# A change to a kernel

A Trainium2 kernel in raw Bass. Each change is traced through the code before it is run; then its result is given, and at the end why.

## The inputs

From the reference program:

~~~python
kernel_name = 'mk_dlrm_tower_d1_rec_r8_0800b3'
~~~

The reference program's inputs, by name, type and shape:

~~~text
r_dense_t: float32 [512, 256]
ids: int32 [512, 26]
tbl_0: float32 [1250, 64]
tbl_1: float32 [12500, 64]
tbl_2: float32 [12500, 64]
tbl_3: float32 [1250, 64]
tbl_4: float32 [1000, 64]
tbl_5: float32 [1000, 64]
tbl_6: float32 [12500, 64]
tbl_7: float32 [1250, 64]
tbl_8: float32 [1250, 64]
tbl_9: float32 [1250, 64]
tbl_10: float32 [1000, 64]
tbl_11: float32 [12500, 64]
tbl_12: float32 [1000, 64]
tbl_13: float32 [1000, 64]
tbl_14: float32 [1000, 64]
tbl_15: float32 [125000, 64]
tbl_16: float32 [1250, 64]
tbl_17: float32 [125000, 64]
tbl_18: float32 [1250, 64]
tbl_19: float32 [125000, 64]
tbl_20: float32 [12500, 64]
tbl_21: float32 [12500, 64]
tbl_22: float32 [1000, 64]
tbl_23: float32 [1000, 64]
tbl_24: float32 [12500, 64]
tbl_25: float32 [1000, 64]
W_top1: float32 [768, 512]
b_top1: float32 [512]
W_top2: float32 [512, 256]
b_top2: float32 [256]
W_top3: float32 [256, 1]
L0_rec_Wd: float32 [128, 256]
L0_rec_gd: float32 [128]
L0_rec_bd: float32 [128]
L0_rec_Ws: float32 [128, 64]
L0_rec_gs: float32 [128]
L0_rec_bs: float32 [128]
L0_rec_Wsi: float32 [32, 26]
L0_rec_gsi: float32 [32]
L0_rec_bsi: float32 [32]
L0_rec_Wl: float32 [512, 528]
L0_rec_gl: float32 [512]
L0_rec_bl: float32 [512]
~~~

## The kernel

This version passes the check below. Parts that the changes do not touch are left out, as marked.

~~~python
import numpy as np
import concourse.bass as bass
from concourse import mybir
from contextlib import ExitStack
BATCH = 512
N_SP = 26
D_SP = 64
E = 128
PROJ = 32
D_DENSE = 256
MAXD = 512
DIMS = 384
# ... lines 13 to 19 stand in the diff
CHUNKS = 4
EX = HALF // CHUNKS
SLOTS = 2 * EX // 4
COLS = EX * PROJ
LAST_OF = [((EX * (m + 1)) * N_SP - 1) // P for m in range(CHUNKS)]
PAIRS = [list(range(0 if m == 0 else LAST_OF[m - 1] + 1, LAST_OF[m] + 1)) for m in range(CHUNKS)]
NEEDS = [list(range(EX * m * N_SP // P, LAST_OF[m] + 1)) for m in range(CHUNKS)]
FIRST_EX = [P * g // N_SP for g in range(GROUPS)]
SPAN = max((P * g + P - 1) // N_SP - FIRST_EX[g] + 1 for g in range(GROUPS))
PAIR_CHUNKS = PROJ // 2 * PROJ // P
EXTRA = 2 + 2 * PROJ
GRAM = 2 + PROJ
DUP = PROJ // 2
ZB = 2 + (GRAM + DUP) * PROJ
def feature_pairs():
    k = 1 + np.arange(PAIR_CHUNKS)[:, None, None] * 4 + np.arange(4)[None, :, None]
    first = np.broadcast_to(np.arange(PROJ)[None, None, :], (PAIR_CHUNKS, 4, PROJ))
    return first.reshape(PAIR_CHUNKS, P), ((first + k) % PROJ).reshape(PAIR_CHUNKS, P), \
        np.broadcast_to(k, first.shape).reshape(PAIR_CHUNKS, P)
def example_order():
    order = np.zeros(P, np.int64)
    for b in range(P):
# ... lines 42 to 48 stand in the diff
    ctx = ExitStack()
    with ctx:
        def sb(name, shape, dt=F32):
            return ctx.enter_context(nc.sbuf_tensor(name, shape, dt))
        def bank(name, cols=512):
            return ctx.enter_context(nc.psum_tensor(name, [P, cols], F32))
        def sem(name):
            return ctx.enter_context(nc.semaphore(name))
# ... lines 57 to 78 stand in the diff
        bl = part(B, b_at, 3)
        b1 = part(B, b_at, HT)
        b2 = part(B, b_at, H2 // P)
        w3 = part(B, b_at, H2 // P)
        gb = part(B, b_at, 4 * PAIR_CHUNKS).rearrange("p (w c) -> p w c", w=4)
        gb_x = part(B, b_at, 2)[0:PROJ, :]
        hot = part(B, b_at, 3 * PAIR_CHUNKS * EXTRA).rearrange("p (w c n) -> p w c n", w=3, c=PAIR_CHUNKS)
        hot_x = part(B, b_at, 2 * EXTRA)[0:PROJ, :].rearrange("p (w n) -> p w n", w=2)
        ones = sb("ones", [P, P])
        quad = sb("quad", [P, P])
        wsc = sb("wsc", [P, P])
        ws_g = sb("ws_g", [D_SP + 1, E])
        proj = sb("proj", [P, GROUPS, SPAN, PROJ])
        wsi_c = sb("wsi_c", [N_SP, PROJ])
# ... lines 93 to 104 left out
        w2 = sb("w2", [P, HT, H2])
        bias1 = sb("bias1", [P, HT])
        bias_row = sb("bias_row", [1, H1])
        dn = sb("dn", [P, 2, BATCH])
        wd = sb("wd", [P, 2, E])
# ... lines 110 to 112 left out
        h1_dense = sb("h1_dense", [P, HT, BATCH])
        rows_t = sb("rows_t", [P, 4, P])
        prod = sb("prod", [P, 4, 2, D_SP])
# ... lines 116 to 118 left out
        mix = sb("mix", [D_SP + 1, 2, EX, PROJ])
# ... lines 120 to 122 left out
        y_inv = sb("y_inv", [P, 2 * EX])
        tok = sb("tok", [P, 2, 2 * EX, GRAM])
        grams = sb("grams", [P, GRAM, CHUNKS * SLOTS])
# ... lines 126 to 132 stand in the diff
        z_inv = sb("z_inv", [P, P])
        h1_pre = sb("h1_pre", [P, HT, P])
        h1 = sb("h1", [P, HT, P])
        h2 = sb("h2", [P, H2 // P, P])
        y_sb = sb("y_sb", [1, BATCH])
        p_rt = bank("p_rt")
        p_q = bank("p_q")
        p_mix = bank("p_mix")
        p_y = bank("p_y", 1024)
        p_g = bank("p_g")
        p_a = bank("p_a")
# ... lines 144 to 151 stand in the diff
            "bias_done")
        wsi_ready, wsc_ready, quad_ready, wd_ready, proj_ready, bs_ready, select_ready, x_ready = sems(
            "wsi_ready", "wsc_ready", "quad_ready", "wd_ready", "proj_ready", "bs_ready", "select_ready", "x_ready")
        dense_done, dense_out, pair_means, extra_mean, pairs_ready, wf_ready, bias_ready, top_ready = sems(
            "dense_done", "dense_out", "pair_means", "extra_mean", "pairs_ready", "wf_ready", "bias_ready", "top_ready")
        bias_out, bias_turned, share_ready = sems("bias_out", "bias_turned", "share_ready")
        gathered = sems(*[f"gathered{m}" for m in range(CHUNKS)])
        rt_done, rt_out, q_done, prod_done, q_red, q_rooted, q_inverted, rows_scaled, mix_done, mix_out = sems(
            "rt_done", "rt_out", "q_done", "prod_done", "q_red", "q_rooted", "q_inverted", "rows_scaled",
            "mix_done", "mix_out")
        y_done, y_squared, y_red, y_rooted, y_inverted, tok_made, x_put, gram_done, gram_out = sems(
            "y_done", "y_squared", "y_red", "y_rooted", "y_inverted", "tok_made", "x_put", "gram_done", "gram_out")
        z_turned, zb_made, zt_done, zt_out, zc_done, zc_out, z_squared, z_summed, zvar_done, z_rooted = sems(
            "z_turned", "zb_made", "zt_done", "zt_out", "zc_done", "zc_out", "z_squared", "z_summed", "zvar_done",
            "z_rooted")
        z_inverted, h1_done, h1_scaled, h1_summed, h1_out, h2_done, h2_out, out_done, out_put, stored = sems(
            "z_inverted", "h1_done", "h1_scaled", "h1_summed", "h1_out", "h2_done", "h2_out", "out_done", "out_put",
            "stored")
        block = ctx.enter_context(nc.Block())
        def back(t, m, k):
            return (t, m - k) if k <= m else (t - 1, m - k + CHUNKS)
        def real(t, m=0):
            return not isinstance(t, int) or 0 <= t < TILES
        def n(t, m=0):
            return CHUNKS * t + m + 1
# ... lines 177 to 185 stand in the diff
            return (lo - EX * m) * PROJ, (hi - EX * m) * PROJ, lo - FIRST_EX[g], hi - FIRST_EX[g]
# ... lines 187 to 195 stand in the diff
            sp.dma_start(wx[:, :], w_dense_token).then_inc(wp_in, 16)
            sp.wait_ge(gathered[0], 32 * len(PAIRS[0]))
            for k in range(3):
                sp.dma_start(w1[:, k, :], w_top1[:, k, :]).then_inc(w1_in, 16)
            for k in range(HT // 2):
                sp.dma_start(w2[:, 2 * k:2 * k + 2, :], w_top2[:, 2 * k:2 * k + 2, :]).then_inc(w2_in, 16)
            sp.wait_ge(out_put, TILES)
            sp.dma_start(out, y_sb[:, :]).then_inc(stored, 16)
            sp.wait_ge(stored, 16)
        @block.gpsimd
        def _(pool):
            pool.wait_ge(ids_in, 16)
            pool.tensor_tensor(idx[:, :, :], ids_sb[:, 0:TILES, :],
                               ids_sb[:, TILES:TILES + 1, :].broadcast_to([P, TILES, 2 * GROUPS]), ALU.add)\
                .then_inc(idx_made, 1)
            pool.wait_ge(idx_made, 1)
            for t in range(TILES):
                for m in range(CHUNKS):
                    if t:
                        pool.wait_ge(mix_done, n(t - 1, min(m + 1, CHUNKS - 1)))
                    for g in PAIRS[m]:
                        for half in range(2):
                            c = half * GROUPS + g
                            pool.indirect_dma_start(
                                out=rows[:, g, half, :], out_offset=None, in_=table,
                                in_offset=bass.IndirectOffsetOnAxis(ap=idx[:, t, c:c + 1], axis=0))\
                                .then_inc(gathered[m], 16)
        @block.tensor
        def _(pe):
# ... lines 225 to 243 stand in the diff
                at = {0: p_y[:, 0:BATCH], 1: p_y[:, BATCH:2 * BATCH], 2: p_g[:, :], 3: p_b[:, :]}[h]
                pe.wait_ge(w1_d_in, 16)
                if h == 3:
                    pe.wait_ge(x_rooted, 1)
                for k in range(2):
                    mm = pe.matmul(at, w1_d[:, k, h * P:(h + 1) * P], dn[:, k, :], start=(k == 0), stop=(k == 1))
                mm.then_inc(dense_done, 1)
            def extra_weights(chunks):
                pe.wait_ge(select_ready, 1)
                pe.wait_ge(bias_ready, 1)
                pe.wait_ge(wp_in, 32)
                for c in chunks:
                    pe.matmul(p_b[0:EXTRA, :], m_sel[:, c, :], wp[:, c, :], start=(c == 0), stop=False)
                if PAIR_CHUNKS - 1 in chunks:
                    pe.matmul(p_b[0:EXTRA, :], m_x[:, :], wx[:, :], start=False, stop=True).then_inc(extra_done, 1)
            def top_bias():
                pe.wait_ge(dense_out, HT)
                pe.wait_ge(b_in, 16)
                pe.wait_ge(w1_in, 48)
                for k in range(3):
                    mm = pe.matmul(p_b[0:1, :], bl[:, k:k + 1], w1[:, k, :], start=(k == 0), stop=(k == 2))
                mm.then_inc(bias_done, 1)
            def turn_bias():
                pe.wait_ge(bias_out, 1)
                for h in range(HT):
                    mm = pe.matmul(p_b[:, h * P:(h + 1) * P], bias_row[:, h * P:(h + 1) * P], ones[0:1, :],
                                   start=True, stop=True)
                mm.then_inc(bias_turned, 1)
            def transpose_rows(t, m):
                pe.wait_ge(gathered[m], 32 * len(PAIRS[m]) * (t + 1))
                for i, g in enumerate(PAIRS[m]):
                    mm = pe.transpose(p_rt[:, i * P:(i + 1) * P],
                                      rows[:, g, :, :].rearrange("p h d -> p (h d)"), ident)
                mm.then_inc(rt_done, 1)
            def quad_rows(t, m):
                pe.wait_ge(rt_out, n(t, m))
                for i in range(len(PAIRS[m])):
                    mm = pe.matmul(p_q[:, i * P:(i + 1) * P], rows_t[:, i, :], quad[:, :], start=True, stop=True)
                mm.then_inc(q_done, 1)
            def mix_tables(t, m):
                pe.wait_ge(rows_scaled, n(t, m))
                for i, g in enumerate(NEEDS[m]):
                    lo, hi, j0, j1 = chunk_cols(g, m)
                    mm = pe.matmul(p_mix[:, lo:hi], rows[:, g, :, :].rearrange("p h d -> p (h d)"),
                                   proj[:, g, j0:j1, :], start=(i == 0), stop=(i == len(NEEDS[m]) - 1),
                                   skip_group_check=True)
                mm.then_inc(mix_done, 1)
            def widen(t, m):
                for half in range(2):
                    pe.wait_ge(mix_out, 2 * n(t, m) - 1 + half)
                    free_after(pe, tok_made, 2 * n(t, m) - 3 + half)
                    pe.matmul(p_y[:, half * COLS:(half + 1) * COLS], ws_g[:, :],
                              mix[:, half, :, :].rearrange("p b q -> p (b q)"), start=True, stop=True)\
                        .then_inc(y_done, 1)
            def token_products(t, m):
                pe.wait_ge(tok_made, 2 * n(t, m))
                pe.wait_ge(x_put, n(t, m))
                free_after(pe, gram_out, n(t, m) - 1)
                for b in range(2 * EX):
                    j, s = b % 4, (EX // 4) * (b // EX) + b % EX // 4
                    mm = pe.matmul(p_g[32 * j:32 * j + 32, s * GRAM:(s + 1) * GRAM], tok[:, m % 2, b, 2:GRAM],
# ... lines 305 to 311 stand in the diff
                pe.transpose(to_b[0:EXTRA, 0:P], zb[:, 0:EXTRA], ident)
                pe.matmul(to_b[0:1, 0:P], ones[:, 0:1], xt[:, bass.ds(t * P, P)], start=True, stop=True)
# ... lines 314 to 343 stand in the diff
                        mm = pe.matmul(to_b[:, o * P:(o + 1) * P], w2[:, k, o * P:(o + 1) * P], h1[:, k, :],
# ... lines 345 to 351 stand in the diff
                mm.then_inc(out_done, 1)
            def step(t, m):
                before, third = back(t, m, 1), back(t, m, 3)
                if real(t):
                    transpose_rows(t, m)
                if m == 0 and isinstance(t, int) and t == 0:
                    dense_share(2)
                if m == 1 and real(t - 2):
                    feature_variance(t - 2)
                if real(*before):
                    mix_tables(*before)
                if m == 0 and real(t - 2):
                    interact(t - 2)
                if m == 2 and real(t - 2):
                    top2(t - 2)
                if real(t):
                    quad_rows(t, m)
                if m == 3 and real(t - 1):
                    turn_features(t - 1)
                if real(*third):
                    token_products(*third)
                if m == 1 and real(t - 2):
                    top1(t - 2)
                if m == 2 and real(t - 2):
                    top3(t - 2)
# ... lines 377 to 382 stand in the diff
            dense_share(1)
            step(0, 0)
            dense_share(3)
            pe.wait_ge(dense_out, 2)
            step(0, 1)
            top_bias()
            pe.wait_ge(proj_ready, 2)
            step(0, 2)
            turn_bias()
            extra_weights([0, 1])
            step(0, 3)
            extra_weights([2, 3])
            step(1, 0)
            step(1, 1)
            step(1, 2)
            pe.wait_ge(x_ready, TILES)
            pe.wait_ge(wf_ready, 1)
            step(1, 3)
            pe.wait_ge(pairs_ready, PAIR_CHUNKS)
            pe.wait_ge(top_ready, 3)
            pe.wait_ge(w2_in, 32)
            with pe.Fori(2, TILES) as t:
# ... lines 405 to 429 stand in the diff
            act.wait_ge(x_var, 1)
            act.activation(x_std[:, :], p_b[:, :], ACT.Sqrt, bias=eps).then_inc(x_rooted, 1)
            def rows_out(t, m):
                act.wait_ge(rt_done, n(t, m))
                w = len(PAIRS[m]) * P
                act.activation(rows_t[:, 0:len(PAIRS[m]), :], p_rt[:, 0:w], ACT.Copy).then_inc(rt_out, 1)
            def mix_move(t, m):
                act.wait_ge(mix_done, n(t, m))
                for half in range(2):
                    act.activation(mix[0:D_SP, half, :, :].rearrange("p b q -> p (b q)"),
                                   p_mix[half * D_SP:(half + 1) * D_SP, :], ACT.Copy).then_inc(mix_out, 1)
            def row_root(t, m):
                act.wait_ge(q_red, n(t, m))
                k = len(PAIRS[m])
                act.activation(q_std[:, 0:k, :], q_var[:, 0:k, :], ACT.Sqrt, bias=eps).then_inc(q_rooted, 1)
            def gram_move(t, m):
                if m == 0:
                    free_after(act, zb_made, t)
                act.wait_ge(gram_done, n(t, m))
                act.activation(grams[:, :, m * SLOTS:(m + 1) * SLOTS].rearrange("p c s -> p s c"),
                               p_g[:, 0:SLOTS * GRAM].rearrange("p (s c) -> p s c", c=GRAM),
                               ACT.Copy).then_inc(gram_out, 1)
# ... lines 452 to 462 left out
            def token_root(t, m):
                act.wait_ge(y_red, 2 * n(t, m))
                act.activation(y_std[:, :], y_var[:, :], ACT.Sqrt, bias=eps).then_inc(y_rooted, 1)
            def dense_move(h):
                act.wait_ge(dense_done, h + 1)
                at = {0: p_y[:, 0:BATCH], 1: p_y[:, BATCH:2 * BATCH], 2: p_g[:, :], 3: p_b[:, :]}[h]
                act.activation(h1_dense[:, h, :], at, ACT.Copy).then_inc(dense_out, 1)
            def centre_extra():
                act.wait_ge(extra_mean, 1)
                act.activation(wf[:, :], p_b[0:EXTRA, :], ACT.Identity, bias=less_mean_x).then_inc(wf_ready, 1)
            def scale_pairs(c):
                act.wait_ge(pair_means, 1)
                act.wait_ge(extra_done, 1)
                act.activation(wp[:, c, :], wp[:, c, :], ACT.Identity, bias=less_mean[:, c:c + 1],
                               scale=aa[:, c:c + 1]).then_inc(pairs_ready, 1)
            def bias_move():
                act.wait_ge(bias_done, 1)
                act.activation(bias_row[:, :], p_b[0:1, :], ACT.Copy).then_inc(bias_out, 1)
            def add_bias(h):
                act.wait_ge(bias_ready, 1)
                act.activation(h1_dense[:, h, :], h1_dense[:, h, :], ACT.Identity, bias=bias1[:, h:h + 1])\
                    .then_inc(share_ready, 1)
            def scale_top(k):
# ... lines 486 to 519 stand in the diff
                if m == 0 and isinstance(t, int) and t == 0:
                    dense_move(2)
                if m == 1 and real(t - 2):
                    feature_root(t - 2)
                if real(*second):
                    token_root(*second)
                if real(*before):
                    mix_move(*before)
                if m == 0 and real(t - 2):
                    interactions_out(t - 2)
                if m == 2 and real(t - 2):
# ... lines 531 to 536 stand in the diff
                    gram_move(*third)
                if m == 2 and real(t - 2):
                    outputs(t - 2)
                if between:
                    between()
                if real(*before):
                    put_dense_token(*before)
                    square(*before)
                if m == 1 and real(t - 2):
                    relu1(t - 2)
            dense_move(0)
            dense_move(1)
# ... lines 549 to 560 stand in the diff
            t, u = TILES - 1, TILES - 2
            token_root(t, 2)
            mix_move(t, 3)
            gram_move(t, 1)
            put_dense_token(t, 3)
# ... lines 566 to 579 stand in the diff
            outputs(t)
        @block.vector
        def _(dve):
# ... lines 583 to 586 left out
                dve.wait_ge(dve_step, steps[0])
            dve.memset(ones[:, :], 1.0).then_inc(ones_made, 1)
# ... lines 589 to 608 stand in the diff
                                   ALU.subtract))
            def make_proj(g0, g1):
                wide = [P, g1 - g0, SPAN, PROJ]
                dve.tensor_tensor(proj[:, g0:g1, :, :], wsi_rows[:, g0:g1, :].unsqueeze(2).broadcast_to(wide),
                                  own[:, g0:g1, :].unsqueeze(3).broadcast_to(wide), ALU.mult).then_inc(proj_ready, 1)
            make_proj(0, LAST_OF[0] + 1)
            dve.wait_ge(ws_ws, 1)
            dve.tensor_tensor(quad[:, :], p_mix[:, 0:P], same_half, ALU.mult).then_inc(quad_ready, 1)
            dve.tensor_copy(ws_g[D_SP:D_SP + 1, :], bs_row)
            dve.wait_ge(col_sums, 1)
            for half in range(2):
                i = dve.tensor_copy(mix[D_SP:D_SP + 1, half, :, :],
                                    p_q[D_SP:D_SP + 1, 0:PROJ].unsqueeze(1).broadcast_to([1, EX, PROJ]))
            i.then_inc(bs_ready, 1)
            def dense_token(t):
                at = slice(t * P, (t + 1) * P)
                dve.wait_ge(x_rooted, 1)
                done(dve.reciprocal(xt[:, at], x_std[:, at]))
                done(dve.tensor_tensor(xt[:, at], xt[:, at], p_a[:, at], ALU.mult))
                dve.tensor_scalar(xt[:, at], xt[:, at], gd, bd, ALU.mult, ALU.add).then_inc(x_ready, 1)
            def selectors():
                dve.wait_ge(b_in, 16)
# ... lines 631 to 640 left out
                dve.scalar_tensor_tensor(out=m_x[:, :], in0=hot_x[:, 1, :], scalar=gb_x[:, 1:2], in1=m_x[:, :],
                                         op0=ALU.mult, op1=ALU.add).then_inc(select_ready, 1)
            def pair_sums(chunks):
                dve.wait_ge(wp_in, 32)
                for c in chunks:
                    i = dve.tensor_reduce(row_sum[:, c:c + 1], wp[:, c, :], AX.X, ALU.add)
                if PAIR_CHUNKS - 1 in chunks:
                    done(i)
                    dve.scalar_tensor_tensor(out=less_mean, in0=row_sum, scalar=-1.0 / MAXD, in1=aa, op0=ALU.mult,
                                             op1=ALU.mult).then_inc(pair_means, 1)
            def extra_sums():
                dve.wait_ge(extra_done, 1)
                done(dve.tensor_reduce(row_sum_x, p_b[0:EXTRA, :], AX.X, ALU.add))
                dve.tensor_scalar(less_mean_x, row_sum_x, -1.0 / MAXD, None, ALU.mult).then_inc(extra_mean, 1)
# ... lines 655 to 658 left out
            def scale_rows(t, m):
# ... lines 660 to 662 left out
                dve.tensor_tensor(prod[:, 0:k, :, :], p_q[:, 0:k * P].rearrange("p (g h d) -> p g h d", h=2, d=D_SP),
                                  here, ALU.mult).then_inc(prod_done, 1)
# ... lines 665 to 669 left out
                dve.tensor_tensor(here, here, q_inv[:, 0:k, :].unsqueeze(3).broadcast_to([P, k, 2, D_SP]),
                                  ALU.mult).then_inc(rows_scaled, 1)
# ... lines 672 to 677 left out
            def make_tokens(t, m):
# ... lines 679 to 682 left out
                for half in range(2):
                    b = slice(half * EX, (half + 1) * EX)
                    dve.tensor_tensor(tok[:, m % 2, b, 2:GRAM],
                                      p_y[:, half * COLS:(half + 1) * COLS].rearrange("p (b q) -> p b q", q=PROJ),
                                      y_inv[:, b].unsqueeze(2).broadcast_to([P, EX, PROJ]), ALU.mult)\
                        .then_inc(tok_made, 1)
            def features(t):
                dve.wait_ge(gram_out, n(t, CHUNKS - 1))
                free_after(dve, zt_done, t)
                dve.transpose(zb[:, 2:2 + GRAM * PROJ], grams[:, :, :].rearrange("p c s -> p (c s)"))\
                    .then_inc(z_turned, 1)
                dve.wait_ge(z_turned, 2 * t + 1)
                at = 2 + GRAM * PROJ
                dve.tensor_copy(zb[:, at:at + DUP * PROJ], zb[:, 2 + 2 * PROJ:2 + (2 + DUP) * PROJ])\
                    .then_inc(z_turned, 1)
                dve.wait_ge(z_turned, 2 * t + 2)
                base = zb[:, EXTRA + PROJ:EXTRA + PROJ + 1]
                diagonals = bass.AP(base.tensor, base.offset, [base.ap[0], [PROJ, PROJ // 2], [PROJ + 1, PROJ]])
                dve.tensor_copy(zp[:, :].rearrange("p (k q) -> p k q", q=PROJ), diagonals).then_inc(zb_made, 1)
            def sum_squares(t):
                dve.wait_ge(z_squared, t + 1)
                dve.tensor_reduce(z_sum[:, :], z_sq[:, :, :].rearrange("p o b -> p b o"), AX.X, ALU.add)\
                    .then_inc(z_summed, 1)
            def invert_deviation(t):
# ... lines 707 to 713 stand in the diff
                dve.tensor_tensor(h1_pre[:, :, :], to[:, :].rearrange("p (h b) -> p h b", h=HT),
                                  z_inv[:, :].unsqueeze(1).broadcast_to([P, HT, P]), ALU.mult).then_inc(h1_scaled, 1)
# ... lines 716 to 718 left out
            def step(t, m, between=None):
                before, second = (back(t, m, k) for k in (1, 2))
                if real(*second):
                    make_tokens(*second)
                if m == 1 and real(t - 2):
                    invert_deviation(t - 2)
                if real(t):
                    scale_rows(t, m)
                if m == 0 and real(t - 2):
                    sum_squares(t - 2)
                if m == 1 and real(t - 2):
                    first_layer(t - 2)
                if m == 2 and real(t - 1):
                    features(t - 1)
                if between:
                    between()
                if real(*before):
# ... lines 736 to 752 stand in the diff
                    step(t, m)
            t, u = TILES - 1, TILES - 2
# ... lines 755 to 765 stand in the diff
    import concourse.bacc as bacc
    from concourse.bass_utils import run_bass_kernel_spmd
    x = {k: np.asarray(v) for k, v in inputs.items()}
    tables = [x[f"tbl_{k}"] for k in range(N_SP)]
    table = np.concatenate(tables, axis=0)
    starts = np.cumsum([0] + [t.shape[0] for t in tables[:-1]]).astype(np.int32)
    def cols(*parts):
        out = []
        for p in parts:
            p = np.asarray(p, np.float32).reshape(p.shape[0], -1)
            out.append(np.concatenate([p, np.zeros((P - p.shape[0], p.shape[1]), np.float32)]))
        return np.ascontiguousarray(np.concatenate(out, axis=1))
    def halves(v, k):
        return v.reshape(k, P).T
    flat = np.arange(GROUPS * P).reshape(GROUPS, P)
    of_table, of_example = flat % N_SP, flat // N_SP
    offsets = np.tile(starts[of_table].T, (1, 2))
    ids = x["ids"].reshape(TILES, 2 * GROUPS, P).transpose(2, 0, 1)
    ids = np.ascontiguousarray(np.concatenate([ids, offsets[:, None, :]], axis=1)).astype(np.int32)
    wsi, ws = x["L0_rec_Wsi"], x["L0_rec_Ws"]
# ... lines 786 to 795 stand in the diff
    wl_t = x["L0_rec_Wl"].T
    w_pairs = wl_t[i * (i - 1) // 2 + j]
    w_pairs[twice] = 0
    w_pairs = np.ascontiguousarray(w_pairs.transpose(1, 0, 2))
    tok = np.arange(PROJ) + 1
    w_dense_token = np.ascontiguousarray(wl_t[tok * (tok - 1) // 2])
    gsi, bsi = x["L0_rec_gsi"], x["L0_rec_bsi"]
    gb = np.stack([gsi[first], gsi[second], bsi[first], bsi[second]]).transpose(2, 0, 1)
    hot = np.zeros((P, 3, PAIR_CHUNKS, EXTRA), np.float32)
    for c in range(PAIR_CHUNKS):
        hot[np.arange(P), 0, c, 2 + PROJ + first[c]] = 1
        hot[np.arange(P), 1, c, 2 + PROJ + second[c]] = 1
        hot[:, 2, c, 1] = E
    hot_x = np.zeros((PROJ, 2, EXTRA), np.float32)
    hot_x[np.arange(PROJ), 0, 2 + np.arange(PROJ)] = 1
    hot_x[:, 1, 0] = 1
    setup_b = cols(x["L0_rec_gd"][:, None], x["L0_rec_bd"][:, None], halves(x["L0_rec_gl"][:DIMS], 3),
                   halves(x["L0_rec_bl"][:DIMS], 3), halves(x["b_top1"], H1 // P), halves(x["b_top2"], H2 // P),
                   halves(x["W_top3"][:, 0], H2 // P), gb, np.stack([gsi, bsi], axis=1), hot, hot_x)
    w1 = x["W_top1"]
    w1, w1_dense = (w.reshape(-1, P, H1).transpose(1, 0, 2) for w in (w1[:DIMS], w1[MAXD:]))
    w2 = x["W_top2"].reshape(H1 // P, P, H2).transpose(1, 0, 2)
# ... lines 818 to 824 stand in the diff
    args = [nc.dram_tensor(k, v.shape, mybir.dt.from_np(v.dtype), kind="ExternalInput").ap()
            for k, v in arrays.items()]
    out = nc.dram_tensor("out_y", (1, BATCH), mybir.dt.float32, kind="ExternalOutput").ap()
    dlrm_tower(nc, *args, out)
    r = run_bass_kernel_spmd(nc, [arrays], core_ids=[0])
    y = r.results[0]["out_y"].reshape(TILES, P)
    got = np.zeros((TILES, P), np.float32)
    got[:, order] = y
    return got.reshape(BATCH, 1)
~~~

## The check

Each version is built for the chip and then run in the instruction-level simulator with its race detector on. The run must end, and the outputs must be finite and agree with the reference within bounds. A version can fail by a data race, a semaphore race, a deadlock, NaN or inf, wrong values, a read of memory that it has not written, or a refusal by the build. The simulator fills memory that was never written with NaN and refuses most reads of bytes that still belong to an earlier tile.

## Change 1, to the kernel above

~~~diff
--- before.py
+++ after.py
@@ -13,7 +13,7 @@
 H1, H2 = 512, 256
 EPS = 1e-5
 P = 128
-WAKE = 10
+WAKE = 8
 TILES = BATCH // P
 HALF = P // 2
 GROUPS = HALF * N_SP // P
@@ -42,7 +42,7 @@
         half, m, i = b // HALF, b % HALF // EX, b % EX
         order[32 * (i % 4) + SLOTS * m + (EX // 4) * half + i // 4] = b
     return order
-def dlrm_tower(nc, table, ids, setup_a, setup_b, w_pairs, w_dense_token, w_top1, w_top1_dense, w_top2, dense, w_dense, out):
+def dlrm_tower(nc, table, ids, first, setup_a, setup_b, w_pairs, w_dense_token, w_top1, w_top1_dense, w_top2, dense, w_dense, out):
     F32, I32 = mybir.dt.float32, mybir.dt.int32
     ALU, ACT, AX = mybir.AluOpType, mybir.ActivationFunctionType, mybir.AxisListType
     HT = H1 // P
@@ -57,22 +57,23 @@
         ids_sb = sb("ids_sb", [P, TILES + 1, 2 * GROUPS], I32)
         idx = sb("idx", [P, TILES, 2 * GROUPS], I32)
         rows = sb("rows", [P, GROUPS, 2, D_SP])
+        F = sb("first_sb", [P, first.shape[1]])
         A = sb("setup_a_sb", [P, setup_a.shape[1]])
         B = sb("setup_b_sb", [P, setup_b.shape[1]])
-        a_at, b_at = [0], [0]
+        f_at, a_at, b_at = [0], [0], [0]
         def part(of, at, n):
             at[0] += n
             return of[:, at[0] - n:at[0]]
+        centre = part(F, f_at, P)
+        ws2 = part(F, f_at, P)
+        wsi_t = part(F, f_at, PROJ)[0:N_SP, :]
+        eps = part(F, f_at, 1)
         ident = part(A, a_at, P)
-        centre = part(A, a_at, P)
         same_half = part(A, a_at, P)
-        ws2 = part(A, a_at, P)
         gs_row = part(A, a_at, E)
         wsi_rows = part(A, a_at, GROUPS * PROJ).rearrange("p (g q) -> p g q", g=GROUPS)
         own = part(A, a_at, GROUPS * SPAN).rearrange("p (g j) -> p g j", g=GROUPS)
-        wsi_t = part(A, a_at, PROJ)[0:N_SP, :]
         bs_row = part(A, a_at, E)[D_SP:D_SP + 1, :]
-        eps = part(A, a_at, 1)
         gd = part(B, b_at, 1)
         bd = part(B, b_at, 1)
         gl = part(B, b_at, 3)
@@ -126,7 +127,8 @@
         zb = sb("zb", [P, ZB])
         zp = sb("zp", [P, PAIR_CHUNKS * P])
         zt = sb("zt", [P, PAIR_CHUNKS + 1, P])
-        zc = sb("zc", [P, 4, P])
+        zc_loop = sb("zc", [P, 4, P])
+        zc_last = sb("zc_last", [P, 4, P])
         z_sq = sb("z_sq", [P, 4, P])
         z_sum = sb("z_sum", [P, P])
         z_std = sb("z_std", [P, P])
@@ -144,8 +146,8 @@
         p_b = bank("p_b")
         def sems(*names):
             return [ctx.enter_context(nc.semaphore(name)) for name in names]
-        ids_in, a_in, b_in, wp_in, w1_in, w1_d_in, w2_in, dn_in = sems(
-            "ids_in", "a_in", "b_in", "wp_in", "w1_in", "w1_d_in", "w2_in", "dn_in")
+        ids_in, first_in, a_in, b_in, wp_in, w1_in, w1_d_in, w2_in, wd_in, dn_in = sems(
+            "ids_in", "first_in", "a_in", "b_in", "wp_in", "w1_in", "w1_d_in", "w2_in", "wd_in", "dn_in")
         ones_made, tok_ones_made, dve_step, idx_made = sems("ones_made", "tok_ones_made", "dve_step", "idx_made")
         ws_centred, col_sums, ws_ws, x_proj, x_var, x_squared, x_rooted, extra_done, bias_done = sems(
             "ws_centred", "col_sums", "ws_ws", "x_proj", "x_var", "x_squared", "x_rooted", "extra_done",
@@ -177,9 +179,9 @@
         def free_after(eng, sem, count):
             if not isinstance(count, int) or count > 0:
                 eng.wait_ge(sem, count)
-        def banks(t):
+        def places(t):
             last = isinstance(t, int) and t == TILES - 1
-            return (p_mix, p_rt) if last else (p_a, p_b)
+            return (p_mix, p_rt, zc_last) if last else (p_a, p_b, zc_loop)
         def chunk_cols(g, m):
             lo = max(FIRST_EX[g], EX * m)
             hi = min((P * g + P - 1) // N_SP, EX * m + EX - 1) + 1
@@ -187,9 +189,10 @@
         @block.sync
         def _(sp):
             sp.dma_start(ids_sb[:, :, :], ids).then_inc(ids_in, 16)
+            sp.dma_start(F[:, :], first).then_inc(first_in, 16)
+            sp.dma_start(wd[:, :, :], w_dense).then_inc(wd_in, 16)
+            sp.dma_start(dn[:, :, :], dense).then_inc(dn_in, 16)
             sp.dma_start(A[:, :], setup_a).then_inc(a_in, 16)
-            sp.dma_start(wd[:, :, :], w_dense).then_inc(dn_in, 16)
-            sp.dma_start(dn[:, :, :], dense).then_inc(dn_in, 16)
             sp.dma_start(w1_d[:, :, :], w_top1_dense).then_inc(w1_d_in, 16)
             sp.dma_start(B[:, :], setup_b).then_inc(b_in, 16)
             sp.dma_start(wp[:, :, :], w_pairs).then_inc(wp_in, 16)
@@ -225,19 +228,19 @@
             pe.wait_ge(ones_made, 1)
             for _ in range(WAKE):
                 pe.matmul(p_b[:, 0:P], ones[:, :], ones[:, :], start=True, stop=True)
-            pe.wait_ge(a_in, 16)
+            pe.wait_ge(first_in, 16)
             pe.matmul(p_rt[:, 0:P], centre, ws2, start=True, stop=True)
             pe.matmul(p_rt[:, P:2 * P], ws2, centre, start=True, stop=True).then_inc(ws_centred, 1)
             pe.wait_ge(wsi_ready, 1)
             pe.matmul(p_q[D_SP:D_SP + 1, 0:PROJ], ones[0:N_SP, 0:1], wsi_c[:, :], start=True, stop=True)\
                 .then_inc(col_sums, 1)
-            pe.wait_ge(wsc_ready, 1)
-            pe.matmul(p_mix[:, 0:P], wsc[:, :], wsc[:, :], start=True, stop=True).then_inc(ws_ws, 1)
             pe.wait_ge(wd_ready, 1)
-            pe.wait_ge(dn_in, 32)
+            pe.wait_ge(dn_in, 16)
             for k in range(2):
                 mm = pe.matmul(p_a[:, :], wd[:, k, :], dn[:, k, :], start=(k == 0), stop=(k == 1))
             mm.then_inc(x_proj, 1)
+            pe.wait_ge(wsc_ready, 1)
+            pe.matmul(p_mix[:, 0:P], wsc[:, :], wsc[:, :], start=True, stop=True).then_inc(ws_ws, 1)
             pe.wait_ge(x_squared, 1)
             pe.matmul(p_b[:, :], ones[:, :], x_sq[:, :], start=True, stop=True).then_inc(x_var, 1)
             def dense_share(h):
@@ -305,7 +308,7 @@
                                    tok[:, m % 2, b, :], start=True, stop=True)
                 mm.then_inc(gram_done, 1)
             def turn_features(t):
-                to, to_b = banks(t)
+                to, to_b, _ = places(t)
                 pe.wait_ge(zb_made, t + 1)
                 if to is p_a:
                     free_after(pe, out_put, t)
@@ -314,30 +317,32 @@
                 for c in range(PAIR_CHUNKS):
                     mm = pe.transpose(to[:, c * P:(c + 1) * P], zp[:, c * P:(c + 1) * P], ident)
                 mm.then_inc(zt_done, 1)
-            def interact(t):
-                to, _ = banks(t)
+            def interact(t, blocks=range(4)):
+                to, _, _ = places(t)
                 pe.wait_ge(zt_out, t + 1)
-                for o in range(4):
+                for o in blocks:
                     for c in range(PAIR_CHUNKS):
                         pe.matmul(to[:, o * P:(o + 1) * P], wp[:, c, o * P:(o + 1) * P], zt[:, c, :],
                                   start=(c == 0), stop=False)
                     mm = pe.matmul(to[:, o * P:(o + 1) * P], wf[:, o * P:(o + 1) * P],
                                    zt[0:EXTRA, PAIR_CHUNKS, :], start=False, stop=True)
-                mm.then_inc(zc_done, 1)
+                if 3 in blocks:
+                    mm.then_inc(zc_done, 1)
             def feature_variance(t):
-                _, to_b = banks(t)
+                _, to_b, _ = places(t)
                 pe.wait_ge(z_summed, t + 1)
                 pe.matmul(to_b[:, 0:P], ones[:, :], z_sum[:, :], start=True, stop=True).then_inc(zvar_done, 1)
-            def top1(t):
-                to, _ = banks(t)
+            def top1(t, blocks=range(HT)):
+                to, _, zc = places(t)
                 pe.wait_ge(zc_out, t + 1)
-                for h in range(HT):
+                for h in blocks:
                     for k in range(3):
                         mm = pe.matmul(to[:, h * P:(h + 1) * P], w1[:, k, h * P:(h + 1) * P], zc[:, k, :],
                                        start=(k == 0), stop=(k == 2))
-                mm.then_inc(h1_done, 1)
+                if HT - 1 in blocks:
+                    mm.then_inc(h1_done, 1)
             def top2(t):
-                _, to_b = banks(t)
+                _, to_b, _ = places(t)
                 pe.wait_ge(h1_out, t + 1)
                 for o in range(H2 // P):
                     for k in range(HT):
@@ -345,7 +350,7 @@
                                        start=(k == 0), stop=(k == HT - 1))
                 mm.then_inc(h2_done, 1)
             def top3(t):
-                to, _ = banks(t)
+                to, _, _ = places(t)
                 pe.wait_ge(h2_out, t + 1)
                 for k in range(H2 // P):
                     mm = pe.matmul(to[0:1, 0:P], w3[:, k:k + 1], h2[:, k, :], start=(k == 0), stop=(k == 1))
@@ -377,6 +382,7 @@
                 if real(*before):
                     widen(*before)
             dense_share(0)
+            pe.wait_ge(a_in, 16)
             pe.wait_ge(quad_ready, 1)
             pe.wait_ge(bs_ready, 1)
             pe.wait_ge(proj_ready, 1)
@@ -405,25 +411,29 @@
                 for m in range(CHUNKS):
                     step(t, m)
             t, u = TILES - 1, TILES - 2
+            token_products(t, 1)
             mix_tables(t, 3)
-            token_products(t, 1)
+            interact(u, [0])
             widen(t, 3)
             token_products(t, 2)
-            interact(u)
+            interact(u, [1, 2])
             token_products(t, 3)
+            interact(u, [3])
+            turn_features(t)
             feature_variance(u)
-            top1(u)
-            turn_features(t)
+            top1(u, [0, 1])
             interact(t)
+            top1(u, [2, 3])
+            top1(t, [0, 1])
+            feature_variance(t)
+            top1(t, [2, 3])
             top2(u)
-            feature_variance(t)
-            top1(t)
             top3(u)
             top2(t)
             top3(t)
         @block.scalar
         def _(act):
-            act.wait_ge(a_in, 16)
+            act.wait_ge(first_in, 16)
             act.activation(q_std[:, 0, 0:1], eps, ACT.Sqrt)
             act.wait_ge(x_proj, 1)
             act.activation(x_sq[:, :], p_a[:, :], ACT.Square, scale=float(E) ** -0.5).then_inc(x_squared, 1)
@@ -486,34 +496,34 @@
                 act.wait_ge(bias_done, 1)
                 act.activation(w1[:, k, :], w1[:, k, :], ACT.Copy, scale=gl[:, k:k + 1]).then_inc(top_ready, 1)
             def features_out(t):
-                to, to_b = banks(t)
+                to, to_b, _ = places(t)
                 act.wait_ge(zt_done, t + 1)
                 act.activation(zt[:, 0:PAIR_CHUNKS, :], to[:, :], ACT.Copy)
                 act.activation(zt[0:EXTRA, PAIR_CHUNKS, :], to_b[0:EXTRA, 0:P], ACT.Copy).then_inc(zt_out, 1)
             def interactions_out(t):
-                to, _ = banks(t)
+                to, _, zc = places(t)
                 act.wait_ge(zc_done, t + 1)
                 act.activation(zc[:, :, :], to[:, :], ACT.Copy).then_inc(zc_out, 1)
                 act.wait_ge(zc_out, t + 1)
                 act.activation(z_sq[:, :, :], zc[:, :, :], ACT.Square, scale=float(MAXD) ** -0.5).then_inc(z_squared, 1)
             def feature_root(t):
-                _, to_b = banks(t)
+                _, to_b, _ = places(t)
                 act.wait_ge(zvar_done, t + 1)
                 act.activation(z_std[:, :], to_b[:, 0:P], ACT.Sqrt, bias=eps).then_inc(z_rooted, 1)
             def relu1(t):
                 act.wait_ge(h1_summed, t + 1)
                 act.activation(h1[:, :, :], h1_pre[:, :, :], ACT.Relu).then_inc(h1_out, 1)
             def relu2(t):
-                _, to_b = banks(t)
+                _, to_b, _ = places(t)
                 act.wait_ge(h2_done, t + 1)
                 for o in range(H2 // P):
                     i = act.activation(h2[:, o, :], to_b[:, o * P:(o + 1) * P], ACT.Relu, bias=b2[:, o:o + 1])
                 i.then_inc(h2_out, 1)
             def outputs(t):
-                to, _ = banks(t)
+                to, _, _ = places(t)
                 act.wait_ge(out_done, t + 1)
                 act.activation(y_sb[:, bass.ds(t * P, P)], to[0:1, 0:P], ACT.Copy).then_inc(out_put, 1)
-            def step(t, m, between=None):
+            def step(t, m, early=None, between=None):
                 before, second, third = (back(t, m, k) for k in (1, 2, 3))
                 if real(t):
                     rows_out(t, m)
@@ -531,6 +541,8 @@
                     relu2(t - 2)
                 if m == 3 and real(t - 1):
                     features_out(t - 1)
+                if early:
+                    early()
                 if real(t):
                     row_root(t, m)
                 if real(*third):
@@ -549,12 +561,12 @@
             step(0, 0)
             step(0, 1, lambda: dense_move(3))
             bias_move()
-            step(0, 2, lambda: scale_top(0))
-            step(0, 3, lambda: [scale_top(1), scale_top(2), add_bias(0)])
-            step(1, 0, lambda: [scale_pairs(0), scale_pairs(1)])
-            step(1, 1, lambda: [scale_pairs(2), add_bias(1)])
-            step(1, 2, lambda: [scale_pairs(3), centre_extra()])
-            step(1, 3, lambda: [add_bias(2), add_bias(3)])
+            step(0, 2, lambda: scale_top(0), lambda: scale_top(1))
+            step(0, 3, lambda: scale_top(2), lambda: add_bias(0))
+            step(1, 0, lambda: scale_pairs(0), lambda: scale_pairs(1))
+            step(1, 1, lambda: centre_extra(), lambda: scale_pairs(2))
+            step(1, 2, lambda: scale_pairs(3), lambda: add_bias(1))
+            step(1, 3, lambda: add_bias(2), lambda: add_bias(3))
             with act.Fori(2, TILES) as t:
                 for m in range(CHUNKS):
                     step(t, m)
@@ -566,14 +578,14 @@
             square(t, 3)
             gram_move(t, 2)
             token_root(t, 3)
+            gram_move(t, 3)
             interactions_out(u)
-            gram_move(t, 3)
+            features_out(t)
             feature_root(u)
-            features_out(t)
+            interactions_out(t)
             relu1(u)
-            interactions_out(t)
+            feature_root(t)
             relu2(u)
-            feature_root(t)
             outputs(u)
             relu1(t)
             relu2(t)
@@ -589,20 +601,21 @@
             dve.memset(tok[:, :, :, 1], 1.0)
             dve.memset(zb[:, 0:1], 0.0)
             done(dve.memset(zb[:, 1:2], 1.0))
-            dve.wait_ge(a_in, 16)
+            dve.wait_ge(first_in, 16)
             mean_t, mean_r = small[0:N_SP, 0:1], small[:, 8:8 + GROUPS]
             done(dve.tensor_reduce(mean_t, wsi_t, AX.X, ALU.add))
             done(dve.tensor_scalar(mean_t, mean_t, 1.0 / PROJ, None, ALU.mult))
             dve.tensor_scalar(wsi_c[:, :], wsi_t, mean_t, None, ALU.subtract).then_inc(wsi_ready, 1)
-            dve.wait_ge(ws_centred, 1)
-            dve.tensor_copy(wsc[:, :], p_rt[:, 0:P]).then_inc(wsc_ready, 1)
-            dve.tensor_tensor(ws_g[0:D_SP, :], p_rt[0:D_SP, P:2 * P], gs_row[0:D_SP, :], ALU.mult)
-            dve.wait_ge(dn_in, 32)
+            dve.wait_ge(wd_in, 16)
             mean_d = small[:, 24:26]
             done(dve.tensor_reduce(mean_d, wd[:, :, :], AX.X, ALU.add))
             done(dve.tensor_scalar(mean_d, mean_d, 1.0 / E, None, ALU.mult))
             dve.tensor_tensor(wd[:, :, :], wd[:, :, :], mean_d.unsqueeze(2).broadcast_to([P, 2, E]),
                               ALU.subtract).then_inc(wd_ready, 1)
+            dve.wait_ge(ws_centred, 1)
+            dve.tensor_copy(wsc[:, :], p_rt[:, 0:P]).then_inc(wsc_ready, 1)
+            dve.wait_ge(a_in, 16)
+            dve.tensor_tensor(ws_g[0:D_SP, :], p_rt[0:D_SP, P:2 * P], gs_row[0:D_SP, :], ALU.mult)
             done(dve.tensor_reduce(mean_r, wsi_rows, AX.X, ALU.add))
             done(dve.tensor_scalar(mean_r, mean_r, 1.0 / PROJ, None, ALU.mult))
             done(dve.tensor_tensor(wsi_rows, wsi_rows, mean_r.unsqueeze(2).broadcast_to([P, GROUPS, PROJ]),
@@ -707,7 +720,7 @@
                 dve.wait_ge(z_rooted, t + 1)
                 dve.reciprocal(z_inv[:, :], z_std[:, :]).then_inc(z_inverted, 1)
             def first_layer(t):
-                to, _ = banks(t)
+                to, _, _ = places(t)
                 dve.wait_ge(z_inverted, t + 1)
                 dve.wait_ge(h1_done, t + 1)
                 free_after(dve, h1_out, t)
@@ -736,17 +749,18 @@
                     token_variance(*before)
             dve.wait_ge(b_in, 16)
             selectors()
+            dense_token(0)
+            dense_token(1)
             step(0, 0)
-            dense_token(0)
+            dense_token(2)
             step(0, 1, lambda: make_proj(LAST_OF[0] + 1, GROUPS))
             pair_sums([0, 1])
             step(0, 2, lambda: finish_bias())
             pair_sums([2, 3])
-            step(0, 3, lambda: dense_token(1))
-            step(1, 0, lambda: dense_token(2))
-            step(1, 1, lambda: [dense_token(3), extra_sums()])
-            step(1, 2)
-            step(1, 3)
+            step(0, 3, lambda: dense_token(3))
+            step(1, 0, lambda: extra_sums())
+            for m in range(1, CHUNKS):
+                step(1, m)
             dve.wait_ge(share_ready, HT)
             with dve.Fori(2, TILES) as t:
                 for m in range(CHUNKS):
@@ -755,11 +769,11 @@
             make_tokens(t, 2)
             token_variance(t, 3)
             make_tokens(t, 3)
+            features(t)
             sum_squares(u)
-            features(t)
             invert_deviation(u)
+            sum_squares(t)
             first_layer(u)
-            sum_squares(t)
             invert_deviation(t)
             first_layer(t)
 def kernel(**inputs):
@@ -786,10 +800,10 @@
     eye = np.eye(P, dtype=np.float32)
     half_of = np.arange(P) // D_SP
     own = (of_example.T[:, :, None] == np.array(FIRST_EX)[None, :, None] + np.arange(SPAN)).astype(np.float32)
-    setup_a = cols(eye, eye - np.float32(1 / P), (half_of[:, None] == half_of) / np.float32(E),
-                   np.concatenate([ws, ws], axis=1), np.broadcast_to(x["L0_rec_gs"], (P, E)),
-                   wsi.T[of_table.T], own, wsi.T, np.broadcast_to(x["L0_rec_bs"], (P, E)),
-                   np.full((P, 1), EPS, np.float32))
+    first_in = cols(eye - np.float32(1 / P), np.concatenate([ws, ws], axis=1), wsi.T,
+                    np.full((P, 1), EPS, np.float32))
+    setup_a = cols(eye, (half_of[:, None] == half_of) / np.float32(E), np.broadcast_to(x["L0_rec_gs"], (P, E)),
+                   wsi.T[of_table.T], own, np.broadcast_to(x["L0_rec_bs"], (P, E)))
     first, second, k = feature_pairs()
     i, j = np.maximum(first, second) + 1, np.minimum(first, second) + 1
     twice = (k == PROJ // 2) & (first >= PROJ // 2)
@@ -818,7 +832,7 @@
     order = example_order()
     dense = x["r_dense_t"].reshape(TILES, P, D_DENSE)[:, order].reshape(BATCH, 2, P).transpose(2, 1, 0)
     w_dense = x["L0_rec_Wd"].reshape(E, 2, P).transpose(2, 1, 0)
-    arrays = {"table": table, "ids": ids, "setup_a": setup_a, "setup_b": setup_b, "w_pairs": w_pairs,
+    arrays = {"table": table, "ids": ids, "first": first_in, "setup_a": setup_a, "setup_b": setup_b, "w_pairs": w_pairs,
               "w_dense_token": w_dense_token, "w_top1": w1, "w_top1_dense": w1_dense, "w_top2": w2, "dense": dense, "w_dense": w_dense}
     arrays = {f"in_{k}": np.ascontiguousarray(v) for k, v in arrays.items()}
     nc = bacc.Bacc("TRN2", target_bir_lowering=False, num_devices=1)
~~~

### Trace

1. Hunks in diff order.
- WAKE 10 to 8: warm-up matmuls into p_b.
- New argument `first` and SBUF tensor F, which takes centre, ws2, wsi_t and eps out of A.
- `zc` becomes zc_loop and zc_last.
- New semaphores first_in and wd_in; dn_in now carries one DMA.
- `banks` becomes `places`, a triple.
- Sync DMA order; PE start-up: first_in, x_proj moved before ws_ws, a_in waited after `dense_share(0)`.
- `interact` and `top1` take block lists; PE, ACT and DVE tails reordered (p_a, p_b, p_mix, p_rt, z_sq, z_sum, z_std, zt).
- ACT `step` gains `early`; prologue lambdas moved.
- DVE start-up order; `dense_token` and `extra_sums` moved earlier.
- Host arrays split.

2. Do the host columns match the parts? F takes P, P, PROJ, 1; `first_in = cols(eye - ..., ws|ws, wsi.T, EPS)` has the same order. A takes ident, same_half, gs_row, wsi_rows, own, bs_row; the new `setup_a` lists exactly these. The `arrays` order is table, ids, first, setup_a and so on, with dense, w_dense last, as in the signature. `first_in` is built before the host's `first, second, k = feature_pairs()` and under another name. All match.

3. Who reads F and A, and after what? PE reads centre and ws2 after `pe.wait_ge(first_in, 16)`. ACT reads eps after first_in. DVE reads wsi_t after first_in, and gs_row, wsi_rows, own, same_half and bs_row after its `a_in` wait, which now sits just before the gs_row multiply. PE's first printed use of ident is `transpose_rows(0, 0)`, after `pe.wait_ge(a_in, 16)`. ACT no longer waits on a_in; its printed bodies read eps, gl and b2, none of them in A. Lines 452-462 are left out. Printed reads are covered.

4. Does start-up cycle? PE: ws_centred, wait wsi_ready, col_sums, wait wd_ready and dn_in 16, x_proj, wait wsc_ready, ws_ws, wait x_squared. DVE: wsi_ready, wd_in 16, wd_ready, wait ws_centred, wsc_ready, then a_in. DVE's wd_ready needs nothing from PE, and ws_centred is PE's first product. ACT's x_squared follows x_proj. There is no cycle. dn_in's old target of 32 is gone at both printed waits, and one DMA gives 16. The late gs_row multiply still reads p_rt; PE rewrites p_rt only after quad_ready, which DVE raises after that multiply and several `done` waits.

5. Do the moved DVE prologue parts hang? `dense_token(0)` waits x_rooted; ACT raises it after x_var, which PE issues before any dense_share. gd and bd are behind `dve.wait_ge(b_in, 16)`. p_a is next written by `turn_features(0)` in step(1,3), behind `pe.wait_ge(x_ready, TILES)`; four dense_token calls give 4. `extra_sums` now stands in step(1,0) and waits extra_done, raised by `extra_weights([2, 3])` after PE step(0,3). That PE step needs tok_made for (0,0), made in DVE step(0,2), and rows_scaled for (0,2). Neither needs DVE step(1,0).

6. ACT's second positional parameter is now `early`, so `step(0, 1, lambda: dense_move(3))` runs earlier. Is its producer there? `dense_share(3)` precedes PE step(0,1), and its p_b write waits x_rooted. top_bias then gets dense_out 4. `scale_top(0)` follows bias_move, so bias_done is already 1. `add_bias(0)` in step(0,3) needs bias_ready from DVE step(0,2), which needs turn_bias after PE step(0,2); PE there needs mix_out for (0,1), moved before ACT's early call. `scale_pairs(0)` early in step(1,0) waits pair_means (DVE, before step(0,3)) and extra_done. `centre_extra` early in step(1,1) waits extra_mean from DVE step(1,0). Totals: top_ready 3, pairs_ready 4, share_ready 4. They meet the waits.

7. Tail, t=3, u=2, PE. `token_products(3,1)` needs tok_made 28 (make_tokens(3,1) in DVE step(3,3)), x_put 14 and gram_out 13; all come from the loop. `interact(u, [0])` needs zt_out 3 from features_out(2) in ACT step(3,3), after which p_a and p_b have been read. Splitting `interact` is safe for has_written: the Trainium skill's PSUM page says a starting matmul clears the bits of its bank and quadrants but not the data, and each 128-column block finishes its group before the next starts. The matmuls between go to p_y and p_g. zc_done rises only with block 3, once.

8. Does `turn_features(3)`, now before `feature_variance(u)`, block? It waits zb_made 4: DVE runs features(3) before sum_squares(u), and needs gram_out 16. ACT runs gram_move(3,3) before interactions_out(u), and its gram_done 16 comes from token_products(3,3), ahead in PE order. Targets p_mix and p_rt are free: widen(3,3) waited for mix_out, quad_rows(3,3) for rt_out. features(3) rewrites zb and zp after zt_done 3.

9. Continue the chain. ACT interactions_out(u) has zc_done 3. features_out(3) has zt_done 4, and PE completes matmuls in program order, so interact(u)'s zt reads are over. DVE sum_squares(u) gives z_summed 3; PE feature_variance(u) gives zvar_done 3; ACT feature_root(u) gives z_rooted 3; DVE inverts. PE top1(u,[0,1]) has zc_out 3, then interact(t) has zt_out 4 and gives zc_done 4. ACT interactions_out(t) follows. PE top1(u,[2,3]) gives h1_done 3. DVE sum_squares(t) has z_squared 4, then first_layer(u). PE top1(t,[0,1]) has zc_out 4; feature_variance(t) has z_summed 4; relu1(u) precedes feature_root(t) on ACT. top2(u) has h1_out 3, relu2(u) has h2_done 3, top3(u), outputs(u), relu1(t). No cycle closes.

10. Is any buffer overwritten early?
- zc: interactions_out(t) may run while top1(u,[2,3]) still reads zc_loop. It writes zc_last, and top1(t) takes the same `zc_last` from `places`.
- z_sq: ACT rewrites it after feature_root(u), hence after zvar_done 3, behind z_summed 3.
- z_sum: sum_squares(t) waits z_squared 4, which ACT issues after that same zvar_done 3, so PE has read it.
- z_std: feature_root(t) follows relu1(u), whose h1_summed 3 follows invert_deviation(u).
- z_inv: invert_deviation(t) waits z_rooted 4, behind that h1_summed 3, so first_layer(u) has used it.
- h1_pre: `free_after(dve, h1_out, t)` waits 3. h1 is rewritten after h2_done 3, h2 after out_done 3.

11. Banks. interactions_out(t) and sum_squares overlap top1(u) in p_a, while ACT reads p_mix. PE re-enters p_mix at top1(t) after zc_out 4. first_layer(u) reads p_a after h1_done 3, and PE next writes it at top3(u), behind h2_out 3. p_rt: feature_variance(t) follows zt_out 4; top2(t) follows h1_out 4, behind feature_root(t). p_b: top2(u) follows h1_out 3, behind feature_root(u). No two engines meet in a bank.

12. Weighing. The riskiest new access is ACT's write for tile 3 while PE still multiplies tile 2's zc; `return (p_mix, p_rt, zc_last) if last` closes it, and z_sq is closed by feature_root(u) standing before interactions_out(t). zc_last adds 2 KiB per partition. No printed line leads to a fault; what remains is left-out ACT lines that might read A. The forecast is a pass.

Verdict before the run: it passes the check (chance of passing: 90 in 100).

### Result

The version passed the check.

## Why change 1 passed

A near version failed with a data race:

~~~text
RaceCondition: Single-core race (core 0)
WRITE(zc) without proper synchronization with prior op READ(zc) which is PE instruction #908, but this WRITE is only synchronized with PE instructions through #904.
Prior Instruction I-1324 :  PE Matmult out=[dt.float32@p_a_set+384:[[512, 128], [1, 128]]] in=[dt.float32@zc_set:[[512, 128], [1, 128]], dt.float32@w1_set+384:[[1536, 128], [1, 128]]] start_tensor_calc=True stop_tensor_calc=False tile_size=(128, 128) tile_position=(0, 0) 
[cut]
~~~

From that version to this one (the hunks that bear on the fault; 8 others are left out):

~~~diff
--- before.py
+++ after.py
@@ -128,5 +128,6 @@
         zp = sb("zp", [P, PAIR_CHUNKS * P])
         zt = sb("zt", [P, PAIR_CHUNKS + 1, P])
-        zc = sb("zc", [P, 4, P])
+        zc_loop = sb("zc", [P, 4, P])
+        zc_last = sb("zc_last", [P, 4, P])
         z_sq = sb("z_sq", [P, 4, P])
         z_sum = sb("z_sum", [P, P])
@@ -179,7 +180,7 @@
             if not isinstance(count, int) or count > 0:
                 eng.wait_ge(sem, count)
-        def banks(t):
+        def places(t):
             last = isinstance(t, int) and t == TILES - 1
-            return (p_mix, p_rt) if last else (p_a, p_b)
+            return (p_mix, p_rt, zc_last) if last else (p_a, p_b, zc_loop)
         def chunk_cols(g, m):
             lo = max(FIRST_EX[g], EX * m)
@@ -329,9 +330,9 @@
                     mm.then_inc(zc_done, 1)
             def feature_variance(t):
-                _, to_b = banks(t)
+                _, to_b, _ = places(t)
                 pe.wait_ge(z_summed, t + 1)
                 pe.matmul(to_b[:, 0:P], ones[:, :], z_sum[:, :], start=True, stop=True).then_inc(zvar_done, 1)
             def top1(t, blocks=range(HT)):
-                to, _ = banks(t)
+                to, _, zc = places(t)
                 pe.wait_ge(zc_out, t + 1)
                 for h in blocks:
@@ -496,10 +497,10 @@
                 act.activation(w1[:, k, :], w1[:, k, :], ACT.Copy, scale=gl[:, k:k + 1]).then_inc(top_ready, 1)
             def features_out(t):
-                to, to_b = banks(t)
+                to, to_b, _ = places(t)
                 act.wait_ge(zt_done, t + 1)
                 act.activation(zt[:, 0:PAIR_CHUNKS, :], to[:, :], ACT.Copy)
                 act.activation(zt[0:EXTRA, PAIR_CHUNKS, :], to_b[0:EXTRA, 0:P], ACT.Copy).then_inc(zt_out, 1)
             def interactions_out(t):
-                to, _ = banks(t)
+                to, _, zc = places(t)
                 act.wait_ge(zc_done, t + 1)
                 act.activation(zc[:, :, :], to[:, :], ACT.Copy).then_inc(zc_out, 1)
~~~

In the tail, PE issues `interact(t)` before `top1(u, [2, 3])`. `interact(t)` raises zc_done to 4, so ACT's `interactions_out(t)` may start its Copy into zc while PE's `top1(u, [2, 3])` still reads tile 2's zc. ACT's wait, `act.wait_ge(zc_done, t + 1)`, covers PE only through `interact(t)`; the top1 products issued after it are not ordered before the write.

The near version has one zc. Its message names that pair: a write to zc, ordered only through PE instruction #904, against a read by #908, a matmul into p_a at column 384 with w1 at 384. That is block h = 3 of `top1(u, [2, 3])`, taking `zc[:, 0, :]`.

Here `return (p_mix, p_rt, zc_last) if last else (p_a, p_b, zc_loop)` sends tile 3's write to another tensor, and `interactions_out` and `top1` both take their zc from `places`. The deciding rule comes from the message: a write needs a wait that covers every earlier reader on another engine.

The version before the change had a single zc too; there `top1(u)` stood whole before `interact(t)`, so zc_done 4 came after all of tile 2's reads.

On a chip. No chip run of this version is shown, and a pass in the simulator leaves that open.

The trace in hindsight. The forecast was right. Step 10 decided it: it found that `interactions_out(t)` may run during `top1(u, [2, 3])` and closed this with zc_last, the pair the near version's message names. One detail of step 6 is false: `early` is the third positional parameter of ACT's `step`, after t and m, not the second; its conclusion, that the lambda in `step(0, 1, lambda: dense_move(3))` now runs earlier, stands. The semaphore counts recompute: tok_made 28, x_put 14 and gram_out 13 for `token_products(3, 1)`, and 2 KiB per partition for zc_last (4 x 128 x 4 bytes). The result settles, for the simulator only, the doubt left by steps 3 and 12, that left-out ACT lines might read A without a wait on a_in. Parts of steps 5, 6 and 7 also lean on left-out lines, such as where bias_ready and x_put are raised.

To carry over. When a reader's blocks are split around the producer that releases the next write of a buffer, check whether the writer's wait still covers the blocks issued after that producer; if not, put those blocks back before the producer, or give the next write a wait that does cover them, or its own buffer, which its reader then takes too.
